# A change to a kernel

A Trainium2 kernel in raw Bass for eight cores. Each change is traced through the code before it is run; then its result is given, and at the end why.

## The inputs

From the reference program:

~~~python
kernel_name = 'mk_vit_tower_postln_d2_tok_img1024_r4_f86a9c'
~~~

The reference program's inputs, by name, type and shape, before any split over the cores:

~~~text
x: float32 [32, 3, 96, 96]
L0_tok_W: float32 [256, 768]
L0_tok_b: float32 [256]
L0_tok_cls_token: float32 [1, 1, 256]
L0_tok_pos_embedding: float32 [1, 37, 256]
L0_attn_q_heads: float32 [256, 256]
L0_attn_k_heads: float32 [256, 256]
L0_attn_v_heads: float32 [256, 256]
L0_attn_output_proj: float32 [256, 256]
L0_ffn_Wr: float32 [8, 256]
L0_ffn_We: float32 [8, 256, 256]
L1_attn_w_q: float32 [16, 64, 256]
L1_attn_w_k: float32 [16, 64, 256]
L1_attn_w_v: float32 [16, 64, 256]
L1_attn_w_o: float32 [1024, 256]
L1_ffn_w_gate: float32 [1024, 256]
L1_ffn_w_up: float32 [1024, 256]
L1_ffn_w_down: float32 [256, 1024]
~~~

## The kernel

This version passes the check below. Parts that the changes do not touch are left out, as marked.

~~~python
from contextlib import ExitStack
import numpy as np
import concourse.bass as bass
from concourse import mybir
F32 = mybir.dt.float32
F32R = mybir.dt.float32r
BF16 = mybir.dt.bfloat16
U32 = mybir.dt.uint32
ALU = mybir.AluOpType
ACT = mybir.ActivationFunctionType
AX = mybir.AxisListType
B, SIDE, PATCH, CH = 32, 96, 16, 3
CORES, PAIRS = 8, 2
PER_SIDE = SIDE // PATCH
S = PER_SIDE * PER_SIDE + 1
IMG = B // CORES // PAIRS
IMAGES = PAIRS * IMG
SLOT = 64
GT = SLOT * (IMG - 1) + S
T = IMAGES * S
TS = IMAGES * SLOT
D = 256
PD = CH * PATCH * PATCH
KP = PD // 128
KD = D // 128
# ... lines 26 to 30 left out
KO = W1 // 128
# ... lines 32 to 34 left out
KF = FF // 128
EPS = 1e-5
# ... lines 37 to 45 left out
ROWS = IMG * CAP
# ... lines 47 to 50 left out
ROUND = 1.5 * 2.0 ** 23
C_MASK, C_BEFORE = 128, 128 + S
# ... lines 53 to 56 left out
C_CLS = C_POS + KD * S
# ... lines 58 to 61 left out
FILLINGS = (
    ("tok", 0, 0), ("tok", 1, 1), ("k0", 0, 3), ("q0", 0, 2), ("s0", 0, 4, 5), ("s0", 1, 6, 7), ("v0", 0, 0),
    ("pt0", 0, 2, 3), ("pt0", 1, 4, 5), ("o0", 0, 7), ("o0", 1, 0), ("y0", 0, 1), ("t0", 0, 2), ("y0", 1, 6), ("t0", 1, 3),
    ("h1t", 0, 4), ("h1t", 1, 5), ("logit", 0, 7), ("logit", 1, 0), ("acc", 0, 2), ("acc", 1, 3), ("place", 0, 1),
    ("xs", 0, 4, 5), ("ye", 0, 6), ("ye", 1, 7), ("gt", 0, 0), ("gt", 1, 1), ("wsum", 0, 4),
# ... lines 67 to 76 stand in the diff
    ctx = ExitStack()
    with ctx:
        def sb(name, shape, dt=F32):
            return ctx.enter_context(nc.sbuf_tensor(name, shape, dt))
        def of_pairs(name, shape, dt=F32):
            return [sb(f"{name}_{g}", shape, dt) for g in range(PAIRS)]
        def sem(name):
            return ctx.enter_context(nc.semaphore(name))
        cst = sb("cst", [128, C_ALL])
        ident = cst[:, 0:128]
        mask_f = cst[0:GT, C_MASK:C_MASK + S]
# ... lines 88 to 91 left out
        pos_t = cst[:, C_POS:C_POS + KD * S].rearrange("p (k s) -> p k s", k=KD)
# ... lines 93 to 97 left out
        mask_b = sb("mask_b", [GT, S], BF16)
        ones = sb("ones", [128, 128])
        ones_b = sb("ones_b", [128, 128], BF16)
        few_ones = sb("few_ones", [128, 32], BF16)
        spare = sb("spare", [128, 1])
# ... lines 103 to 108 stand in the diff
        q1 = space_xw[:, 0:8 * T].rearrange("p (k t) -> p k t", k=8)
        k1 = space_xw[:, 8 * T:16 * T].rearrange("p (k t) -> p k t", k=8)
        space_w0 = sb("space_w0", [128, KD * 4 * D])
# ... lines 112 to 117 left out
        space_vo = sb("space_vo", [128, KD * W1 + KO * D])
        v1w_raw, o1w_raw = space_vo[:, 0:KD * W1], space_vo[:, KD * W1:KD * W1 + KO * D]
# ... lines 120 to 122 left out
        o1w_t = o1w_raw.rearrange("p (k n) -> p k n", k=KO)
# ... lines 124 to 130 left out
        wmean = sb("wmean", [128, 3])
        winv = sb("winv", [128, 3])
        gu_sq = sb("gu_sq", [128, 1])
        gu_size = sb("gu_size", [128, 1])
        h0t = sb("h0t", [128, KD, TS])
        q0, k0_of = sb("q0", [128, KD, T]), sb("k0_of", [128, 2, KD, T])
        v0 = sb("v0", [128, IMAGES, HP, 2 * (D0 + 1)])
        p = [sb(f"p_{b}", [GT, 16, SLOT]) for b in range(2)]
        pt = sb("pt", [GT, 16, 2 * SLOT])
# ... lines 140 to 142 left out
        rsum = of_pairs("rsum", [GT, H])
        o0 = of_pairs("o0", [GT, D])
        o0t = of_pairs("o0t", [128, KD, GT])
        h1 = of_pairs("h1", [GT, D])
        h1t = of_pairs("h1t", [128, KD, GT])
        slot_of = sb("slot_of", [GT, PAIRS, E, CAP])
        spread = sb("spread", [GT, PAIRS, E, PLACES])
        spread_t = of_pairs("spread_t", [128, 2, GT])
        xs = sb("xs", [128, PAIRS, KD, E, PLACES])
        ys = of_pairs("ys", [128, 2, D])
# ... lines 153 to 163 left out
        gates = sb("gates", [GT, PAIRS, E])
        h3 = of_pairs("h3", [GT, D])
        h2 = of_pairs("h2", [GT, D])
# ... lines 167 to 174 stand in the diff
        xscale = of_pairs("xscale", [GT, 1])
        xstep2 = of_pairs("xstep2", [GT, 1])
        hstep = of_pairs("hstep", [GT, 1])
        hstep127 = of_pairs("hstep127", [GT, 1])
        hleast = of_pairs("hleast", [GT, 1])
        xqt = of_pairs("xqt", [128, KD, GT], BF16)
        relu, hid, hidr, xr, z2 = [], [], [], [], []
        for space in (space_qk1, space_vo):
# ... lines 183 to 185 left out
            xr.append(space[0:GT, 3072:3328])
            z2.append(space[0:GT, 3328:3584])
        hmax = of_pairs("hmax", [GT, 1])
        hsize = of_pairs("hsize", [GT, 1])
        hscale = of_pairs("hscale", [GT, 1])
        ystep = of_pairs("ystep", [GT, 1])
        xgu = of_pairs("xgu", [GT, 1])
        yunit = of_pairs("yunit", [GT, 1])
        hqt = of_pairs("hqt", [128, KF, GT], BF16)
        res = of_pairs("res", [128, D])
        stats = of_pairs("stats", [GT, 4, 6])
        mv = of_pairs("mv", [GT, 4, 2])
        var_eps = of_pairs("var_eps", [GT, 4])
        rstd = of_pairs("rstd", [GT, 4])
# ... lines 200 to 206 stand in the diff
        v1w_hi_ready, v1w_lo_ready = sem("v1w_hi_ready"), sem("v1w_lo_ready")
        whole_h2t, h2t_ready = sem("whole_h2t"), sem("h2t_ready")
        o1t_ready = sem("o1t_ready")
        nmax_ready, p_exp = [sem("nmax0_ready"), sem("nmax1_ready")], [sem("p0_exp"), sem("p1_exp")]
        psums_ready, pshare_ready, p_shared = sem("psums_ready"), sem("pshare_ready"), sem("p_shared")
        pt_even, pt_odd = [sem("pt0_even"), sem("pt1_even")], [sem("pt0_odd"), sem("pt1_odd")]
        ys_ready = [sem("ys0_ready"), sem("ys1_ready")]
        spread_ready = sem("spread_ready")
        out_done = sem("out_done")
        pos_ready = sem("pos_ready")
        ones_ready, ones_b_ready = sem("ones_ready"), sem("ones_b_ready")
        tables_ready = sem("tables_ready")
        v0_ones = sem("v0_ones")
        wabs_ready, wmean_ready = sem("wabs_ready"), sem("wmean_ready")
# ... lines 221 to 230 stand in the diff
        esum_ready, share_ready = sem("esum_ready"), sem("share_ready")
        gate1_ready, gate2_ready = sem("gate1_ready"), sem("gate2_ready")
        cmax_ready, cmax127_ready, xstep_ready, xscale_ready = sem("cmax_ready"), sem("cmax127_ready"), sem("xstep_ready"), sem("xscale_ready")
        hstep127_ready, hleast_ready = sem("hstep127_ready"), sem("hleast_ready")
        xstep2_ready, hstep_ready = sem("xstep2_ready"), sem("hstep_ready")
        xr_ready = sem("xr_ready")
# ... lines 237 to 242 stand in the diff
        def half_banks(kind, n):
            b = BANKS_OF[kind, n][0]
            return psum[0:GT, b:b + 2, 0:4 * PAIRS * S].rearrange("p j (x s) -> p j x s", s=S)
        def score_rows(b):
            return p[b][:, :, 0:S].rearrange("p (z x) s -> p z x s", z=2)
        def drained_when(kind, n):
            if kind == "k0":
                return drained[kind], 2
            if kind in ("v0", "xs"):
# ... lines 252 to 257 stand in the diff
                return h2_ready, n + 1
            if kind == "gu":
                return (relu_ready, hid_ready)[n % 2], n // 2 + 1
            if kind == "wsum":
                return wmean_ready, n + 1
            if kind == "ot1":
                return o1t_ready, 2 * n + 2
            return drained[kind], n + 1
        claimed = []
        holders = {i: [] for i in range(8)}
        def claim(pe, kind, n=0):
            want = FILLINGS[len(claimed)]
            assert want[0:2] == (kind, n), f"{kind} {n} out of order"
            claimed.append((kind, n))
            for held in dict.fromkeys(h for i in want[2:] for h in holders[i]):
                if held[0] in ("pt0", "pt1"):
                    pe.wait_ge(pt_even[int(held[0][2])], held[1] + 1)
                    pe.wait_ge(pt_odd[int(held[0][2])], held[1] + 1)
                else:
                    pe.wait_ge(*drained_when(*held))
            for i in want[2:]:
                holders[i] = [(kind, n)]
            return bank_of(kind, n)
        def image(g, a):
            n = IMG * g + a
            return slice(n * S, n * S + S)
        def side(a, n=S):
            return slice(SLOT * a, SLOT * a + n)
        def packed(x):
            return x.rearrange("p (i s) -> p i s", s=SLOT)[:, :, 0:S]
        def tokens(g):
            return slice(g * IMG * SLOT, g * IMG * SLOT + GT)
        def rows(ps, n, width=GT):
            return ps[:, 0:n * width].rearrange("p (k t) -> p k t", k=n)
# ... lines 292 to 305 left out
        def _(sp):
# ... lines 307 to 310 left out
            for i, kind in ((1, "k0"), (0, "q0")):
                c = slice(i * D, (i + 1) * D)
                sp.dma_start(qk0w_t[:, :, c], qk0w[:, :, c]).then_inc(w_in[kind], 16)
# ... lines 314 to 323 left out
            sp.dma_start(ff_raw[2][:, :], wd).then_inc(w_in["down"], 16)
# ... lines 325 to 330 left out
        def _(pe):
            def mm(o, l, r, first=True, last=True):
                return nc.tensor.matmul(o, l, r, start=first, stop=last)
# ... lines 334 to 359 left out
            def project0(kind, at):
                ps = claim(pe, kind)
                pe.wait_ge(w_in[kind], 16)
# ... lines 363 to 368 left out
                last.then_inc(full[kind], 1)
# ... lines 370 to 381 left out
            def masks(layer, b):
                kind = f"s{layer}"
# ... lines 384 to 406 left out
            def p_flip(layer, b):
                kind = f"pt{layer}"
# ... lines 409 to 417 left out
                last.then_inc(full[kind], 1)
# ... lines 419 to 443 left out
            def out0(g):
# ... lines 445 to 448 left out
                last.then_inc(full["y0"], 1)
# ... lines 450 to 465 left out
            def places():
# ... lines 467 to 469 left out
                mm(ps[0:GT, 0:PAIRS * E], before_b[:, :], chosen[:, :, :].rearrange("p g e -> p (g e)")).then_inc(full["place"], 1)
# ... lines 471 to 479 left out
            def spread_flip(g):
                ps = claim(pe, "gt", g)
                pe.wait_ge(spread_ready, IMG)
                flip(ps, spread[:, g, :, :].rearrange("p e x -> p (e x)"), 2).then_inc(full["gt"], 1)
            def experts(g):
# ... lines 485 to 495 left out
                last.then_inc(full["ye"], 1)
            def combine(g):
# ... lines 498 to 501 left out
                last.then_inc(full["acc"], 1)
            def h2_flip(g):
# ... lines 504 to 506 left out
                pe.wait_ge(h2_ready, g + 1)
                flip(ps, h2[g], KD).then_inc(full["h2t"], 1)
# ... lines 509 to 518 left out
            def project1(f):
                ps = claim(pe, "qk1", f)
                pe.wait_ge(w_in["qk1a" if f < 4 else "qk1b"], 16)
                if f == 0:
                    pe.wait_ge(whole_h2t, PAIRS)
                for m in range(2):
                    for k in range(KD):
                        c = (2 * f + m) * 128
                        last = mm(ps[:, m * T:(m + 1) * T].rearrange("p (i s) -> p i s", s=S), qk1w_t[:, k, c:c + 128],
                                  packed(h2t[:, k, :]), k == 0, k == KD - 1)
                last.then_inc(full["qk1"], 1)
            def mix1(b):
                claim(pe, "ot1", b)
                pe.wait_ge(pt_even[1], b + 1)
                pe.wait_ge(pt_odd[1], b + 1)
                for g in range(PAIRS):
                    pe.wait_ge(drained["v1"], 2 * g + b + 1)
                    for i in range(4):
                        for z in range(2):
                            for a in range(IMG):
                                k, y = 2 * z + i // 2, i % 2
                                c = (PAIRS * k + g) * S
                                h = 8 * b + i + 4 * z
# ... lines 542 to 560 stand in the diff
                    keep_warm(WARM_NORM, ps)
                pe.wait_ge(xr_ready, g + 1)
                flip(ps, xr[g], KD).then_inc(full["xqt"], 1)
            def gate_up(g, u):
                ps = claim(pe, "gu", 4 * g + u)
# ... lines 566 to 569 left out
                for k in range(KD):
                    last = mm(ps[0:GT, :], xqt[g][:, k, :], w[:, k, (u // 2) * 512:(u // 2) * 512 + 512], k == 0, k == KD - 1)
                last.then_inc(full["gu"], 1)
            def hidr_flip(g, u):
                ps = claim(pe, "hqt", 2 * g + u)
# ... lines 575 to 578 left out
                flip(ps, hidr[g][:, 512 * u:512 * u + 512], 4).then_inc(full["hqt"], 1)
            def down(g):
                ps = claim(pe, "down", g)
# ... lines 582 to 588 stand in the diff
                ps = claim(pe, "wsum", i)
                pe.wait_ge(ones_ready, 1)
                pe.wait_ge(wabs_ready, 2 * i + 2)
                for half in range(2):
                    last = mm(ps[:, 0:1], ones[:, :], wabs[:, 2 * i + half:2 * i + half + 1], half == 0, half == 1)
                last.then_inc(full["wsum"], 1)
            pe.wait_ge(ones_b_ready, 2)
            warm_up()
            embed()
# ... lines 598 to 604 stand in the diff
            scores0(1)
            values0()
            p_flip(0, 0)
# ... lines 608 to 645 left out
            scores1(1)
            p_flip(1, 0)
            values1(1, 0)
# ... lines 649 to 664 stand in the diff
            xr_flip(1)
            keep_warm(2, banks[6])
            for u in GU_ORDER[1]:
                gate_up(1, u)
            keep_warm(8, banks[6])
            hidr_flip(0, 0)
# ... lines 671 to 679 stand in the diff
            def copy(o, i, scale=1.0):
                return nc.scalar.activation(o, i, ACT.Copy, scale=scale)
            def keep_q0():
                act.wait_ge(full["q0"], 1)
                copy(q0[:, :, :], rows(bank_of("q0"), KD, T), D0 ** -0.5).then_inc(drained["q0"], 1)
            def keep_v0(t):
                act.wait_ge(full["v0"], 1)
                act.wait_ge(v0_ones, 1)
                r = side(t, SLOT)
                copy(v0[r, :, :, t * (D0 + 1):t * (D0 + 1) + D0],
                     bank_of("v0")[r, :].rearrange("p (i h d) -> p i h d", i=IMAGES, h=HP)).then_inc(drained["v0"], 1)
            def exponentials(layer, b):
                act.wait_ge(drained[f"s{layer}"], b + 1)
                nc.scalar.activation(p[b][:, :, 0:S], p[b][:, :, 0:S], ACT.Exp).then_inc(p_exp[layer], 1)
            def keep_pt(layer, b):
                act.wait_ge(full[f"pt{layer}"], b + 1)
                copy(pt_of(b, 0), pt_ps(layer, b, 0)).then_inc(pt_even[layer], 1)
            def keep_o0t(g):
                act.wait_ge(full["t0"], g + 1)
                copy(o0t[g][:, :, :], rows(bank_of("t0", g), KD)).then_inc(drained["t0"], 1)
            def keep_h1t(g):
                act.wait_ge(full["h1t"], g + 1)
                copy(h1t[g][:, :, :], rows(bank_of("h1t", g), KD)).then_inc(drained["h1t"], 1)
            def keep_xs():
                act.wait_ge(full["xs"], 1)
                act.wait_ge(rest_ready, 2)
                copy(xs_of(0), xs_ps(0)).then_inc(drained["xs"], 1)
            def keep_spread(g):
                act.wait_ge(full["gt"], g + 1)
                copy(spread_t[g][:, :, :], rows(bank_of("gt", g), 2)).then_inc(drained["gt"], 1)
            def keep_ys():
                act.wait_ge(full["ye"], 1)
                copy(ys[0][:, :, :], bank_of("ye", 0).rearrange("p (u d) -> p u d", u=2)).then_inc(ys_ready[0], 1)
            def keep_h2t(g):
                act.wait_ge(full["h2t"], g + 1)
                ps = rows(bank_of("h2t", g), KD)
                copy(h2t[:, :, tokens(g)], ps).then_inc(whole_h2t, 1)
                copy(h2t_hi[g][:, :, :], ps).then_inc(drained["h2t"], 1)
# ... lines 718 to 722 left out
            def keep_v1(g, u):
                act.wait_ge(full["v1"], 2 * g + u + 1)
                ps = bank_of("v1", 2 * g + u)
                copy(v1[g][:, 512 * u:512 * u + 512], ps[0:GT, :]).then_inc(drained["v1"], 1)
            def keep_o1t(b):
                act.wait_ge(full["ot1"], b + 1)
                act.wait_ge(rest_ready, 4)
                copy(o1t_of(b, 0), ot1_ps(b, 0)).then_inc(o1t_ready, 1)
            def v1w_high(j):
                act.wait_ge(w_in["v1"], 16)
                c = slice(1024 * j, 1024 * j + 1024)
                copy(v1w_part[0][:, c], v1w_raw[:, c]).then_inc(v1w_hi_ready, 1)
# ... lines 735 to 737 left out
            def size_sum(i, half):
                act.wait_ge(w_in[("gate", "up", "down")[i]], 16)
# ... lines 740 to 742 left out
            def ternary_round(i, half):
                act.wait_ge(winv_ready, i + 1)
                x = ff_raw[i][:, 1024 * half:1024 * half + 1024]
                nc.scalar.activation(x, x, ACT.Identity, scale=winv[:, i:i + 1], bias=magic_t[:, :]).then_inc(wround, 1)
            def relu_gate(g, half):
                act.wait_ge(full["gu"], 4 * g + GU_ORDER[g].index(2 * half) + 1)
                nc.scalar.activation(relu[g][:, half, :], bank_of("gu", 4 * g + 2 * half)[0:GT, :], ACT.Relu).then_inc(relu_ready, 1)
# ... lines 750 to 752 left out
            def round_h(g, half):
                act.wait_ge(hscale_ready, g + 1)
                act.wait_ge(hid_ready, 2 * g + half + 1)
# ... lines 756 to 764 stand in the diff
            exponentials(0, 1)
            keep_pt(0, 0)
            keep_pt(0, 1)
# ... lines 768 to 804 left out
            ternary_round(1, 1)
            keep_o1t(0)
            keep_pt(1, 1)
# ... lines 808 to 824 stand in the diff
                for k in range(KD):
                    dve.wait_ge(full["tok"], k + 1)
                    nc.vector.tensor_tensor(packed(h0t[:, k, :]), bank_of("tok", k)[:, 0:T].rearrange("p (i s) -> p i s", s=S),
                                            pos_t[:, k:k + 1, :].to_broadcast([128, IMAGES, S]), ALU.add).then_inc(drained["tok"], 1)
            def keep_k0_of(par):
                dve.wait_ge(full["k0"], 1)
                nc.vector.tensor_scalar(k0_of[:, par, :, :], rows(bank_of("k0"), KD, T), half_of[:, par:par + 1], None,
                                        ALU.mult).then_inc(drained["k0"], 1)
            def keep_v0(t):
                dve.wait_ge(full["v0"], 1)
                r = side(t, SLOT)
                nc.vector.tensor_copy(v0[r, :, :, t * (D0 + 1):t * (D0 + 1) + D0],
                                      bank_of("v0")[r, :].rearrange("p (i h d) -> p i h d", i=IMAGES, h=HP)).then_inc(drained["v0"], 1)
            def row_max(layer, b):
                dve.wait_ge(full[f"s{layer}"], b + 1)
                nc.vector.tensor_reduce(nmax[b][:, :, :], half_banks(f"s{layer}", b), AX.X, ALU.max, negate=True).then_inc(nmax_ready[layer], 1)
                dve.wait_ge(nmax_ready[layer], b + 1)
                nc.vector.tensor_tensor(score_rows(b), half_banks(f"s{layer}", b),
                                        nmax[b][:, :, :].unsqueeze(3).to_broadcast([GT, 2, 8, S]), ALU.add).then_inc(drained[f"s{layer}"], 1)
# ... lines 844 to 846 left out
            def share_rows(b):
                dve.wait_ge(p_exp[1], b + 1)
                nc.vector.tensor_reduce(psums[b][:, :], p[b][:, :, 0:S], AX.X, ALU.add).then_inc(psums_ready, 1)
# ... lines 850 to 852 left out
                nc.vector.tensor_tensor(p[b][:, :, 0:S], p[b][:, :, 0:S], pshare[b][:, :].unsqueeze(2).to_broadcast([GT, 16, S]),
                                        ALU.mult).then_inc(p_shared, 1)
            def normalise0(g):
                dve.wait_ge(full["o0"], g + 1)
                ps = bank_of("o0", g)[0:GT, 0:H * (D0 + 1)].rearrange("p (h d) -> p h d", h=H)
                nc.vector.reciprocal(rsum[g][:, :], ps[:, :, D0]).then_inc(rsum_ready, 1)
                dve.wait_ge(rsum_ready, g + 1)
# ... lines 860 to 877 stand in the diff
                variance(g, 0, bank_of("y0", g)[0:GT, 0:D])
            def norm0_back(g):
                standardise(g, 0, h1[g][:, :], bank_of("y0", g)[0:GT, 0:D]).then_inc(h1_ready, 1)
# ... lines 881 to 883 left out
            def h2t_low(g):
                dve.wait_ge(drained["h2t"], g + 1)
                nc.vector.tensor_tensor(h2t_lo[g][:, :, :], h2t[:, :, tokens(g)], h2t_hi[g][:, :, :].bitcast(F32),
                                        ALU.subtract).then_inc(h2t_ready, 1)
            def v1w_low(j):
                c = slice(1024 * j, 1024 * j + 1024)
                dve.wait_ge(v1w_hi_ready, j + 1)
                nc.vector.tensor_tensor(v1w_part[1][:, c], v1w_raw[:, c], v1w_part[0][:, c].bitcast(F32), ALU.subtract).then_inc(v1w_lo_ready, 1)
            def keep_ys():
                dve.wait_ge(full["ye"], 2)
                nc.vector.tensor_copy(ys[1][:, :, :], bank_of("ye", 1).rearrange("p (u d) -> p u d", u=2)).then_inc(ys_ready[1], 1)
            def keep_o1t(b):
                dve.wait_ge(full["ot1"], b + 1)
                nc.vector.tensor_copy(o1t_of(b, 1), ot1_ps(b, 1)).then_inc(o1t_ready, 1)
            def choose_top(g):
                dve.wait_ge(full["logit"], g + 1)
                dve.nop(nofuse=True)
                nc.vector.max(top[:, g, :], bank_of("logit", g)[0:GT, 0:E]).then_inc(top_ready, 1)
            def choose_places(g):
                dve.wait_ge(top_ready, g + 1)
                dve.nop(nofuse=True)
                nc.vector.max_index(top_at[:, g, :], top[:, g, :], bank_of("logit", g)[0:GT, 0:E]).then_inc(drained["logit"], 1)
            def choose_rows():
                nc.vector.tensor_tensor(gap[:, :], top[:, :, 1], top[:, :, 0], ALU.subtract).then_inc(gap_ready, 1)
# ... lines 908 to 913 left out
                nc.vector.tensor_tensor(chosen[:, :, :], onehot[:, :, 0, :], onehot[:, :, 1, :], ALU.add).then_inc(chosen_ready, 1)
            def gate_sums():
# ... lines 916 to 918 left out
                nc.vector.tensor_scalar(esum[:, :], egap[:, :], 1.0, None, ALU.add).then_inc(esum_ready, 1)
                nc.vector.tensor_tensor(gate1[:, :, :], onehot[:, :, 1, :], over_experts(egap), ALU.mult).then_inc(gate1_ready, 1)
# ... lines 921 to 923 left out
                nc.vector.tensor_tensor(gate2[:, :, :], gate1[:, :, :], onehot[:, :, 0, :], ALU.add).then_inc(gate1_ready, 1)
                dve.wait_ge(share_ready, 1)
                dve.wait_ge(gate1_ready, 2)
                nc.vector.tensor_tensor(gates[:, :, :], gate2[:, :, :], over_experts(share), ALU.mult).then_inc(gate2_ready, 1)
            def slots():
                dve.wait_ge(full["place"], 1)
                place = bank_of("place")[0:GT, 0:PAIRS * E].rearrange("p (g e) -> p g e", g=PAIRS)
                nc.vector.tensor_tensor(slot_of[:, :, :, :], place.unsqueeze(3).to_broadcast([GT, PAIRS, E, CAP]),
                                        place_of.unsqueeze(1).unsqueeze(1).to_broadcast([GT, PAIRS, E, CAP]), ALU.is_equal).then_inc(drained["place"], 1)
            def spread_gates():
                dve.wait_ge(gate2_ready, 1)
                dve.wait_ge(drained["place"], 1)
                dve.wait_ge(rest_ready, 1)
                for a in range(IMG):
                    nc.vector.tensor_tensor(spread[side(a), :, :, CAP * a:CAP * a + CAP], slot_of[side(a), :, :, :],
                                            gates[side(a), :, :].unsqueeze(3).to_broadcast([S, PAIRS, E, CAP]), ALU.mult).then_inc(spread_ready, 1)
            def norm1_front(g):
                dve.wait_ge(full["acc"], g + 1)
# ... lines 942 to 969 stand in the diff
            def hidden(g, half):
                dve.wait_ge(full["gu"], 4 * g + GU_ORDER[g].index(2 * half + 1) + 1)
                dve.wait_ge(relu2_ready, 2 * g + half + 1)
                nc.vector.tensor_tensor(hid[g][:, half, :], relu[g][:, half, :], bank_of("gu", 4 * g + 2 * half + 1)[0:GT, :], ALU.mult).then_inc(hid_ready, 1)
            def hidden_size(g):
                dve.wait_ge(hid_ready, 2 * g + 2)
                nc.vector.tensor_reduce(hmax[g][:, :], hid[g].rearrange("p u n -> p (u n)"), AX.X, ALU.max,
                                        apply_absolute_value=True).then_inc(hmax_ready, 1)
            def h_scale(g):
                dve.wait_ge(hmax_ready, g + 1)
                dve.wait_ge(hleast_ready, g + 1)
                nc.vector.tensor_scalar(hsize[g][:, :], hmax[g][:, :], 1.0 / 127.0, hleast[g][:, :], ALU.mult, ALU.max).then_inc(hsize_ready, 1)
                dve.wait_ge(hsize_ready, g + 1)
                nc.vector.reciprocal(hscale[g][:, :], hsize[g][:, :]).then_inc(hscale_ready, 1)
            def round_h(g, half):
                dve.wait_ge(hscale_ready, g + 1)
                c = slice(half * 512, half * 512 + 512)
                nc.vector.tensor_scalar(hidr[g][:, c], hid[g][:, half, :], hscale[g][:, :], ROUND, ALU.mult, ALU.add).then_inc(hidr_ready_v, 1)
# ... lines 988 to 1006 stand in the diff
            def ternary_mean(i):
                dve.wait_ge(full["wsum"], i + 1)
                nc.vector.tensor_scalar(wmean[:, i:i + 1], bank_of("wsum", i)[:, 0:1], 1.0 / (D * FF), EPS, ALU.mult, ALU.max).then_inc(wmean_ready, 1)
            def ternary_inverse(i):
                dve.wait_ge(wmean_ready, i + 1)
                nc.vector.reciprocal(winv[:, i:i + 1], wmean[:, i:i + 1]).then_inc(winv_ready, 1)
            def gu_sizes():
# ... lines 1014 to 1020 stand in the diff
                dve.wait_ge(wclip, i + 1)
                nc.vector.tensor_scalar(wq[:, i, :], wq[:, i, :], -1.0, None, ALU.max).then_inc(wq_ready, 1)
            nc.vector.memset(few_ones[:, :], 1.0).then_inc(ones_b_ready, 1)
            nc.vector.memset(ones_b[:, :], 1.0).then_inc(ones_b_ready, 1)
# ... lines 1025 to 1030 stand in the diff
                nc.vector.memset(v0[side(t), :, :, c:c + 1], 1.0).then_inc(v0_ones, 1)
            dve.wait_ge(w_in["const"], 16)
            for k in range(KD):
                nc.vector.tensor_scalar(pos_t[:, k, 1:S], pos_t[:, k, 1:S], tokb_t[:, k:k + 1], None, ALU.add).then_inc(pos_ready, 1)
                nc.vector.tensor_scalar(pos_t[:, k, 0:1], pos_t[:, k, 0:1], cls_t[:, k:k + 1], None, ALU.add).then_inc(pos_ready, 1)
            nc.vector.tensor_copy(ident_b[:, :], ident).then_inc(tables_ready, 1)
            nc.vector.tensor_copy(before_b[:, :], before_f).then_inc(tables_ready, 1)
            nc.vector.tensor_copy(mask_b[:, :], mask_f).then_inc(tables_ready, 1)
# ... lines 1039 to 1042 left out
            dve.wait_ge(rest_ready, 6)
# ... lines 1044 to 1084 left out
            keep_pt(1, 1)
            ternary_mean(2)
            ternary_inverse(2)
# ... lines 1088 to 1102 stand in the diff
            keep_xqt(1)
            hidden(0, 1)
            hidden_size(0)
            h_scale(0)
            hidden(1, 0)
            hidden(1, 1)
# ... lines 1109 to 1122 stand in the diff
                norm3_back(g)
# ... lines 1124 to 1132 stand in the diff
                pool.wait_ge(xstep_ready, g + 1)
                times(xstep2[g][:, :], xstep[g][:, :], xstep[g][:, :]).then_inc(xstep2_ready, 1)
                times(xgu[g][:, :], xstep[g][:, :], gu_size[0:GT, :]).then_inc(xgu_ready, 1)
# ... lines 1136 to 1139 left out
                nc.gpsimd.tensor_scalar(hstep127[g][:, :], hstep[g][:, :], 127.0 / EPS, None, ALU.mult).then_inc(hstep127_ready, 1)
                times(yunit[g][:, :], hstep[g][:, :], wmean[0:GT, 2:3]).then_inc(yunit_ready, 1)
                pool.wait_ge(hstep127_ready, g + 1)
                nc.gpsimd.tensor_tensor(hleast[g][:, :], hstep127[g][:, :], mone[0:GT, :], ALU.pow).then_inc(hleast_ready, 1)
            def y_step(g):
                pool.wait_ge(hsize_ready, g + 1)
                pool.wait_ge(yunit_ready, g + 1)
                nc.gpsimd.tensor_tensor(ystep[g][:, :], hsize[g][:, :], yunit[g][:, :], ALU.mult).then_inc(ystep_ready, 1)
            nc.gpsimd.memset(ones[:, :], 1.0).then_inc(ones_ready, 1)
            nc.gpsimd.memset(h0t[:, :, :].rearrange("p k (i s) -> p (k i) s", s=SLOT)[:, :, S:SLOT], 0.0).then_inc(gaps_ready, 1)
            nc.gpsimd.memset(v0[:, :, :, :], 0.0).then_inc(v0_ones, 1)
            nc.gpsimd.memset(pt[:, :, GT:], 1.0).then_inc(gaps_ready, 1)
            nc.gpsimd.memset(spread[:, :, :, :], 0.0).then_inc(rest_ready, 1)
            nc.gpsimd.memset(xs[:, :, :, :, ROWS:], 0.0).then_inc(rest_ready, 1)
# ... lines 1154 to 1159 stand in the diff
            deviation(0, 0)
            deviation(1, 0)
            for g in range(PAIRS):
                deviation(g, 1)
# ... lines 1164 to 1171 stand in the diff
            deviation(0, 3)
            deviation(1, 3)
_ORDER = ["consts", "xw", "qk0w", "v0w", "o0w", "we", "qk1w", "v1w", "o1w", "wg", "wu", "wd"]
def kernel(**inputs):
# ... lines 1176 to 1178 left out
    def rows(w, k):
        return np.ascontiguousarray(w.reshape(k, 128, -1).transpose(1, 0, 2))
    patches = a["x"].reshape(B, CH, PER_SIDE, PATCH, PER_SIDE, PATCH).transpose(0, 2, 4, 1, 3, 5).reshape(B, S - 1, PD)
    xs = np.zeros((B, S, PD), patches.dtype)
    xs[:, 1:] = patches
    xp = xs.reshape(CORES, T, KP, 128).transpose(0, 3, 2, 1)
    tokw = rows(a["L0_tok_W"].T, KP)
    t = np.arange(GT)
    used = t % SLOT < S
    same = (t[:, None] // SLOT == t[None, :] // SLOT) & used[:, None] & used[None, :]
    s = np.arange(S)
    consts = np.zeros((128, C_ALL), np.float32)
    consts[:, 0:128] = np.eye(128)
    consts[:GT, C_MASK:C_MASK + S] = np.where(used[:, None] & (s[None, :] > t[:, None] % SLOT), MASKED, 0.0)
# ... lines 1193 to 1198 left out
    consts[:, C_POS:C_POS + KD * S] = a["L0_tok_pos_embedding"].reshape(S, KD, 128).transpose(2, 1, 0).reshape(128, -1)
# ... lines 1200 to 1236 left out
~~~

## The check

Each version is built for the chip and then run in the instruction-level simulator with its race detector on. The run must end, and the outputs must be finite and agree with the reference within bounds. A version can fail by a data race, a semaphore race, a deadlock, NaN or inf, wrong values, a read of memory that it has not written, or a refusal by the build. The simulator fills memory that was never written with NaN and refuses most reads of bytes that still belong to an earlier tile. The race detector takes semaphore waits and drains, with what follows from them, as order. Queue order serves between TensorE's matmuls and transposes, except in the row-tile case below; on another engine it does not order a compute instruction's write after an earlier compute instruction's read, whatever the distance. It also counts as data races, when nothing orders them, two engines on one PSUM bank and 32-partition quadrant, reads included; two matmuls from different row tiles of one tiling mode into one bank and quadrant; and two Pool instructions in which different Q7 cores both read or both write the same 16 partitions, the cores being counted from each operand's start partition. A wait on an engine's compute instruction covers its earlier compute instructions. Most reads of SBUF or PSUM bytes last written under another tensor's name are refused, padding included.

## Change 1, to the kernel above

~~~diff
--- before.py
+++ after.py
@@ -67,10 +67,10 @@
     ("h2t", 0, 6), ("v1", 0, 7), ("h2t", 1, 5), ("v1", 1, 0),
     ("qk1", 0, 4), ("qk1", 1, 1), ("qk1", 2, 2), ("qk1", 3, 3), ("s1", 0, 6, 7), ("wsum", 1, 0), ("qk1", 4, 5), ("qk1", 5, 4),
     ("qk1", 6, 0), ("qk1", 7, 1), ("s1", 1, 2, 3), ("pt1", 0, 6, 7), ("v1", 2, 4), ("v1", 3, 5), ("ot1", 0, 0, 1),
-    ("pt1", 1, 2, 3), ("y1", 0, 6), ("y1", 1, 7), ("wsum", 2, 4), ("ot1", 1, 4, 5),
+    ("pt1", 1, 2, 3), ("wsum", 2, 4), ("y1t", 0, 6), ("y1t", 1, 7), ("ot1", 1, 4, 5), ("y1", 0, 6), ("y1", 1, 7),
     ("xqt", 0, 0), ("gu", 0, 1), ("gu", 1, 2), ("gu", 2, 3), ("gu", 3, 4), ("xqt", 1, 5),
-    ("gu", 4, 0), ("gu", 6, 7), ("gu", 5, 1), ("gu", 7, 2), ("hqt", 0, 3), ("hqt", 1, 4), ("hqt", 2, 5), ("hqt", 3, 0),
-    ("down", 0, 1), ("down", 1, 7))
+    ("gu", 4, 0), ("gu", 6, 7), ("gu", 5, 1), ("gu", 7, 2), ("hqt", 0, 3), ("hqt", 1, 4), ("down", 0, 1), ("hqt", 2, 5), ("hqt", 3, 0),
+    ("down", 1, 7))
 BANKS_OF = {f[0:2]: f[2:] for f in FILLINGS}
 KINDS = list(dict.fromkeys(f[0] for f in FILLINGS))
 def vit_tower(nc, consts, xw, qk0w, v0w, o0w, we, qk1w, v1w, o1w, wg, wu, wd, out):
@@ -103,6 +103,7 @@
         mhalf = sb("mhalf", [128, 1])
         mone = sb("mone", [128, 1])
         magic_t = sb("magic_t", [128, 1])
+        nmagic_t = sb("nmagic_t", [128, 1])
         space_xw = sb("space_xw", [128, KP * (T + D)])
         xw_t = space_xw[:, :].rearrange("p (k n) -> p k n", k=KP)
         x_in, tokw_t = xw_t[:, :, 0:T], xw_t[:, :, T:T + D]
@@ -167,8 +168,10 @@
         h2t = sb("h2t", [128, KD, TS])
         h2t_hi = of_pairs("h2t_hi", [128, KD, GT], F32R)
         h2t_lo = of_pairs("h2t_lo", [128, KD, GT], F32R)
+        y1t = sb("y1t", [128, KD, IMAGES * SLOT])
         o1t = sb("o1t", [128, KO, IMAGES * SLOT])
-        centred = of_pairs("centred", [GT, D])
+        lack = of_pairs("lack", [GT, D])
+        nh3 = of_pairs("nh3", [GT, D])
         cmax = of_pairs("cmax", [GT, 1])
         cmax127 = of_pairs("cmax127", [GT, 1])
         xstep = of_pairs("xstep", [GT, 1])
@@ -200,7 +203,7 @@
         psum = ctx.enter_context(nc.psum_tensor("psum", [128, 8, 512], F32))
         banks = [psum[:, i, :] for i in range(8)]
         full = {k: sem("full_" + k) for k in KINDS}
-        drained = {k: sem("drained_" + k) for k in KINDS if k not in ("y0", "gu", "wsum", "acc", "ot1", "pt0", "pt1", "ye")}
+        drained = {k: sem("drained_" + k) for k in KINDS if k not in ("y0", "gu", "wsum", "acc", "ot1", "pt0", "pt1", "ye", "hqt")}
         gaps_ready, rest_ready = sem("gaps_ready"), sem("rest_ready")
         w_in = {k: sem("in_" + k) for k in
                 ["xw0", "xw1", "xw2", "xw3", "const", "q0", "k0", "v0", "o0", "we0", "we1", "we2", "we3", "qk1a", "qk1b", "v1", "o1", "gate", "up", "down"]}
@@ -221,10 +224,10 @@
         winv_ready, gu_sq_ready, gu_size_ready = sem("winv_ready"), sem("gu_sq_ready"), sem("gu_size_ready")
         wround, wclip, wq_ready = sem("wround"), sem("wclip"), sem("wq_ready")
         rsum_ready = sem("rsum_ready")
-        ln_stats = [sem(f"ln_stats{i}") for i in range(4)]
-        ln_var = [sem(f"ln_var{i}") for i in range(4)]
-        ln_shift = [sem(f"ln_shift{i}") for i in range(4)]
-        ln_rstd = [sem(f"ln_rstd{i}") for i in range(4)]
+        ln_stats = sem("ln_stats")
+        ln_var = sem("ln_var")
+        ln_shift = sem("ln_shift")
+        ln_rstd = sem("ln_rstd")
         h1_ready, h2_ready, h3_ready, out_ready = sem("h1_ready"), sem("h2_ready"), sem("h3_ready"), sem("out_ready")
         top_ready, atf_ready = sem("top_ready"), sem("atf_ready")
         onehot_ready, chosen_ready, gap_ready, egap_ready = sem("onehot_ready"), sem("chosen_ready"), sem("gap_ready"), sem("egap_ready")
@@ -237,6 +240,8 @@
         relu_ready, relu2_ready, hid_ready = sem("relu_ready"), sem("relu2_ready"), sem("hid_ready")
         hmax_ready, hsize_ready, hscale_ready = sem("hmax_ready"), sem("hsize_ready"), sem("hscale_ready")
         xgu_ready, yunit_ready, ystep_ready = sem("xgu_ready"), sem("yunit_ready"), sem("ystep_ready")
+        nh3_ready = sem("nh3_ready")
+        hqt_ready, hqt_ready_v = sem("hqt_ready"), sem("hqt_ready_v")
         hidr_ready, hidr_ready_v = sem("hidr_ready"), sem("hidr_ready_v")
         def bank_of(kind, n=0):
             return banks[BANKS_OF[kind, n][0]]
@@ -252,6 +257,8 @@
                 return drained[kind], 2
             if kind == "ye":
                 return ys_ready[n], 1
+            if kind == "hqt":
+                return (hqt_ready_v, 1) if n == 3 else (hqt_ready, n + 1)
             if kind == "y0":
                 return h1_ready, n + 1
             if kind == "acc":
@@ -542,19 +549,22 @@
                                 last = mm(psum[64 * y:64 * y + 64, BANKS_OF["ot1", b][a], c:c + S], v1[g][side(a), D1 * h:D1 * h + D1],
                                           pt[side(a), 8 * b + PAIRS * k + g, side(y)])
                 last.then_inc(full["ot1"], 1)
-            def residual1(g):
-                ps = claim(pe, "y1", g)
-                pe.wait_ge(h2_ready, g + 1)
-                mm(ps[0:GT, 0:D], ident[0:GT, 0:GT], h2[g][:, :], True, False)
-            def out1(g, start, stop):
-                ps = bank_of("y1", g)
+            def out1(m, start, stop):
                 if start == 0:
+                    claim(pe, "y1t", m)
                     pe.wait_ge(w_in["o1"], 16)
                 pe.wait_ge(o1t_ready, 2 * (start // 4) + 2)
+                ps = bank_of("y1t", m)[:, 0:T].rearrange("p (i s) -> p i s", s=S)
                 for k in range(start, stop):
-                    last = mm(ps[0:GT, 0:D], o1t[:, k, IMG * SLOT * g:IMG * SLOT * g + GT], o1w_t[:, k, :], False, k == KO - 1)
+                    last = mm(ps, o1w_t[:, k, m * 128:(m + 1) * 128], packed(o1t[:, k, :]), k == 0, k == KO - 1)
                 if stop == KO:
-                    last.then_inc(full["y1"], 1)
+                    last.then_inc(full["y1t"], 1)
+            def y1_flip(g):
+                ps = claim(pe, "y1", g)
+                pe.wait_ge(drained["y1t"], KD)
+                for m in range(KD):
+                    last = nc.tensor.transpose(ps[0:GT, m * 128:(m + 1) * 128], y1t[:, m, tokens(g)], ident)
+                last.then_inc(full["y1"], 1)
             def xr_flip(g):
                 ps = claim(pe, "xqt", g)
                 if g == 0:
@@ -582,7 +592,7 @@
                 pe.wait_ge(wq_ready, 3)
                 for k in range(KF):
                     if k % 4 == 0:
-                        pe.wait_ge(drained["hqt"], 2 * g + k // 4 + 1)
+                        pe.wait_ge(*drained_when("hqt", 2 * g + k // 4))
                     last = mm(ps[0:GT, 0:D], hqt[g][:, k, :], down_q[:, k, :], k == 0, k == KF - 1)
                 last.then_inc(full["down"], 1)
             def sum_sizes(i):
@@ -598,7 +608,7 @@
             keep_warm(WARM_Q, banks[7])
             project0("k0", D)
             project0("q0", 0)
-            pe.wait_ge(tables_ready, 6)
+            pe.wait_ge(tables_ready, 7)
             masks(0, 0)
             masks(0, 1)
             scores0(0)
@@ -649,16 +659,15 @@
             values1(1, 1)
             mix1(0)
             p_flip(1, 1)
-            residual1(0)
-            residual1(1)
             sum_sizes(2)
             out1(0, 0, 4)
             out1(1, 0, 4)
             mix1(1)
             out1(0, 4, KO)
             out1(1, 4, KO)
+            y1_flip(0)
+            y1_flip(1)
             xr_flip(0)
-            pe.wait_ge(drained["y1"], 1)
             for u in GU_ORDER[0]:
                 gate_up(0, u)
             keep_warm(2, banks[6])
@@ -671,9 +680,9 @@
             keep_warm(2, banks[6])
             hidr_flip(0, 1)
             keep_warm(2, banks[6])
+            down(0)
             hidr_flip(1, 0)
             hidr_flip(1, 1)
-            down(0)
             down(1)
         @block.scalar
         def _(act):
@@ -756,9 +765,24 @@
                 c = slice(half * 512, half * 512 + 512)
                 nc.scalar.activation(hidr[g][:, c], hid[g][:, half, :], ACT.Identity, scale=hscale[g][:, :],
                                      bias=magic_t[0:GT, :]).then_inc(hidr_ready, 1)
+            def lack_of(g):
+                act.wait_ge(ln_var, 4 + g + 1)
+                nc.scalar.activation(lack[g][:, :], bank_of("y1", g)[0:GT, 0:D], ACT.Identity, scale=-1.0,
+                                     bias=mv[g][:, 2, 0:1]).then_inc(drained["y1"], 1)
+            def scale_lack(g):
+                act.wait_ge(drained["y1"], g + 1)
+                act.wait_ge(ln_rstd, 4 + g + 1)
+                copy(nh3[g][:, :], lack[g][:, :], rstd[g][:, 2:3]).then_inc(nh3_ready, 1)
+            def keep_h3(g):
+                act.wait_ge(nh3_ready, g + 1)
+                copy(h3[g][:, :], nh3[g][:, :], -1.0).then_inc(h3_ready, 1)
+            def keep_hqt(g, u):
+                act.wait_ge(full["hqt"], 2 * g + u + 1)
+                nc.scalar.activation(hqt[g][:, 4 * u:4 * u + 4, :], rows(bank_of("hqt", 2 * g + u), 4), ACT.Identity,
+                                     bias=nmagic_t[:, :]).then_inc(hqt_ready, 1)
             act.wait_ge(ones_ready, 1)
             nc.scalar.activation(spare[:, :], ones[:, 0:1], ACT.Exp)
-            act.wait_ge(tables_ready, 6)
+            act.wait_ge(tables_ready, 7)
             keep_q0()
             exponentials(0, 0)
             keep_v0(0)
@@ -808,17 +832,26 @@
             ternary_round(2, 0)
             ternary_round(2, 1)
             keep_o1t(1)
+            lack_of(0)
+            scale_lack(0)
+            lack_of(1)
+            scale_lack(1)
             relu_gate(0, 0)
             square_gate(0, 0)
             relu_gate(0, 1)
             square_gate(0, 1)
+            keep_h3(0)
             relu_gate(1, 0)
             relu_gate(1, 1)
             square_gate(1, 0)
             square_gate(1, 1)
             round_h(0, 0)
             round_h(0, 1)
+            keep_hqt(0, 0)
+            keep_hqt(0, 1)
             round_h(1, 1)
+            keep_h3(1)
+            keep_hqt(1, 0)
         @block.vector
         def _(dve):
             def keep_h0t():
@@ -860,18 +893,18 @@
                 nc.vector.tensor_tensor(o0[g][:, :].rearrange("p (h d) -> p h d", h=H), ps[:, :, 0:D0],
                                         rsum[g][:, :].unsqueeze(2).to_broadcast([GT, H, D0]), ALU.mult).then_inc(drained["o0"], 1)
             def variance(g, i, src):
-                nc.vector.bn_stats(stats[g][:, i, :], src).then_inc(ln_stats[i], 1)
-                dve.wait_ge(ln_stats[i], g + 1)
+                nc.vector.bn_stats(stats[g][:, i, :], src).then_inc(ln_stats, 1)
+                dve.wait_ge(ln_stats, 2 * i + g + 1)
                 dve.nop(nofuse=True)
-                nc.vector.bn_aggr(mv[g][:, i, :], stats[g][:, i, :]).then_inc(ln_var[i], 1)
+                nc.vector.bn_aggr(mv[g][:, i, :], stats[g][:, i, :]).then_inc(ln_var, 1)
                 shifted(g, i)
             def shifted(g, i):
-                dve.wait_ge(ln_var[i], g + 1)
+                dve.wait_ge(ln_var, 2 * i + g + 1)
                 dve.nop(nofuse=True)
-                nc.vector.tensor_scalar(var_eps[g][:, i:i + 1], mv[g][:, i, 1:2], EPS, None, ALU.add).then_inc(ln_shift[i], 1)
+                nc.vector.tensor_scalar(var_eps[g][:, i:i + 1], mv[g][:, i, 1:2], EPS, None, ALU.add).then_inc(ln_shift, 1)
             def standardise(g, i, dst, src):
-                dve.wait_ge(ln_var[i], g + 1)
-                dve.wait_ge(ln_rstd[i], g + 1)
+                dve.wait_ge(ln_var, 2 * i + g + 1)
+                dve.wait_ge(ln_rstd, 2 * i + g + 1)
                 return nc.vector.tensor_scalar(dst, src, mv[g][:, i, 0:1], rstd[g][:, i:i + 1], ALU.subtract, ALU.mult)
             def norm0_front(g):
                 dve.wait_ge(full["y0"], g + 1)
@@ -942,28 +975,35 @@
                 variance(g, 1, bank_of("acc", g)[0:GT, 0:D])
             def norm1_back(g):
                 standardise(g, 1, h2[g][:, :], bank_of("acc", g)[0:GT, 0:D]).then_inc(h2_ready, 1)
+            def keep_y1t(m):
+                dve.wait_ge(full["y1t"], m + 1)
+                dve.wait_ge(whole_h2t, PAIRS)
+                dve.wait_ge(rest_ready, 7)
+                nc.vector.tensor_tensor(packed(y1t[:, m, :]), bank_of("y1t", m)[:, 0:T].rearrange("p (i s) -> p i s", s=S),
+                                        packed(h2t[:, m, :]), ALU.add).then_inc(drained["y1t"], 1)
             def norm2_stats(g):
                 dve.wait_ge(full["y1"], g + 1)
-                variance(g, 2, bank_of("y1", g)[0:GT, 0:D])
-            def norm2_centre(g):
-                dve.wait_ge(ln_var[2], g + 1)
-                nc.vector.tensor_scalar(centred[g][:, :], bank_of("y1", g)[0:GT, 0:D], mv[g][:, 2, 0:1], None, ALU.subtract).then_inc(drained["y1"], 1)
+                nc.vector.bn_stats(stats[g][:, 2, :], bank_of("y1", g)[0:GT, 0:D]).then_inc(ln_stats, 1)
+            def norm2_var(g):
+                dve.wait_ge(ln_stats, 4 + g + 1)
+                dve.nop(nofuse=True)
+                nc.vector.bn_aggr(mv[g][:, 2, :], stats[g][:, 2, :]).then_inc(ln_var, 1)
+                shifted(g, 2)
             def norm2_size(g):
                 dve.wait_ge(drained["y1"], g + 1)
-                nc.vector.tensor_reduce(cmax[g][:, :], centred[g][:, :], AX.X, ALU.max, apply_absolute_value=True).then_inc(cmax_ready, 1)
+                nc.vector.tensor_reduce(cmax[g][:, :], lack[g][:, :], AX.X, ALU.max, apply_absolute_value=True).then_inc(cmax_ready, 1)
                 dve.wait_ge(cmax_ready, g + 1)
-                nc.vector.tensor_scalar(cmax127[g][:, :], cmax[g][:, :], 1.0 / 127.0, None, ALU.mult).then_inc(cmax127_ready, 1)
+                nc.vector.tensor_scalar(cmax127[g][:, :], cmax[g][:, :], -1.0 / 127.0, None, ALU.mult).then_inc(cmax127_ready, 1)
             def norm2_back(g):
-                dve.wait_ge(ln_rstd[2], g + 1)
+                dve.wait_ge(ln_rstd, 4 + g + 1)
                 dve.wait_ge(cmax127_ready, g + 1)
-                nc.vector.tensor_scalar(xstep[g][:, :], cmax127[g][:, :], rstd[g][:, 2:3], EPS / 127.0, ALU.mult, ALU.max).then_inc(xstep_ready, 1)
-                nc.vector.tensor_scalar(h3[g][:, :], centred[g][:, :], rstd[g][:, 2:3], None, ALU.mult).then_inc(h3_ready, 1)
+                nc.vector.tensor_scalar(xstep[g][:, :], cmax127[g][:, :], rstd[g][:, 2:3], -EPS / 127.0, ALU.mult, ALU.min).then_inc(xstep_ready, 1)
                 dve.wait_ge(xstep_ready, g + 1)
                 nc.vector.reciprocal(xscale[g][:, :], xstep[g][:, :]).then_inc(xscale_ready, 1)
             def round_x(g):
                 dve.wait_ge(xscale_ready, g + 1)
-                dve.wait_ge(h3_ready, g + 1)
-                nc.vector.tensor_scalar(xr[g], h3[g][:, :], xscale[g][:, :], ROUND, ALU.mult, ALU.add).then_inc(xr_ready, 1)
+                dve.wait_ge(nh3_ready, g + 1)
+                nc.vector.tensor_scalar(xr[g], nh3[g][:, :], xscale[g][:, :], ROUND, ALU.mult, ALU.add).then_inc(xr_ready, 1)
             def keep_xqt(g):
                 dve.wait_ge(full["xqt"], g + 1)
                 nc.vector.tensor_scalar(xqt[g][:, :, :], rows(bank_of("xqt", g), KD), ROUND, 127.0, ALU.subtract, ALU.min).then_inc(drained["xqt"], 1)
@@ -988,19 +1028,20 @@
             def keep_hqt(g, u):
                 dve.wait_ge(full["hqt"], 2 * g + u + 1)
                 nc.vector.tensor_scalar(hqt[g][:, 4 * u:4 * u + 4, :], rows(bank_of("hqt", 2 * g + u), 4), ROUND, 127.0,
-                                        ALU.subtract, ALU.min).then_inc(drained["hqt"], 1)
+                                        ALU.subtract, ALU.min).then_inc(hqt_ready_v, 1)
             def norm3_sum(g):
                 dve.wait_ge(full["down"], g + 1)
                 dve.wait_ge(ystep_ready, g + 1)
+                dve.wait_ge(h3_ready, g + 1)
                 nc.vector.scalar_tensor_tensor(z2[g], bank_of("down", g)[0:GT, 0:D], ystep[g][:, :], h3[g][:, :],
                                                ALU.mult, ALU.add).then_inc(drained["down"], 1)
             def norm3_stats(g):
                 dve.wait_ge(drained["down"], g + 1)
-                nc.vector.bn_stats(stats[g][:, 3, :], z2[g]).then_inc(ln_stats[3], 1)
+                nc.vector.bn_stats(stats[g][:, 3, :], z2[g]).then_inc(ln_stats, 1)
             def norm3_var(g):
-                dve.wait_ge(ln_stats[3], g + 1)
+                dve.wait_ge(ln_stats, 6 + g + 1)
                 dve.nop(nofuse=True)
-                nc.vector.bn_aggr(mv[g][:, 3, :], stats[g][:, 3, :]).then_inc(ln_var[3], 1)
+                nc.vector.bn_aggr(mv[g][:, 3, :], stats[g][:, 3, :]).then_inc(ln_var, 1)
                 shifted(g, 3)
             def norm3_back(g):
                 standardise(g, 3, res[g][0:GT, :], z2[g]).then_inc(out_ready, 1)
@@ -1014,7 +1055,7 @@
                 dve.wait_ge(wmean_ready, 2)
                 nc.vector.tensor_tensor(gu_sq[:, :], wmean[:, 0:1], wmean[:, 0:1], ALU.mult).then_inc(gu_sq_ready, 1)
                 dve.wait_ge(gu_sq_ready, 1)
-                nc.vector.tensor_tensor(gu_size[:, :], gu_sq[:, :], wmean[:, 1:2], ALU.mult).then_inc(gu_size_ready, 1)
+                nc.vector.tensor_scalar(gu_size[:, :], gu_sq[:, :], wmean[:, 1:2], -1.0, ALU.mult, ALU.mult).then_inc(gu_size_ready, 1)
             def ternary_keep(i):
                 dve.wait_ge(wround, 2 * i + 2)
                 nc.vector.tensor_scalar(wq[:, i, :], ff_raw[i][:, :], ROUND, 1.0, ALU.subtract, ALU.min).then_inc(wclip, 1)
@@ -1025,6 +1066,7 @@
             nc.vector.memset(magic_t[:, :], ROUND).then_inc(tables_ready, 1)
             nc.vector.memset(mhalf[:, :], -0.5).then_inc(tables_ready, 1)
             nc.vector.memset(mone[:, :], -1.0).then_inc(tables_ready, 1)
+            nc.vector.memset(nmagic_t[:, :], -ROUND).then_inc(tables_ready, 1)
             dve.wait_ge(v0_ones, 1)
             for t in range(KD):
                 c = t * (D0 + 1) + D0
@@ -1088,15 +1130,17 @@
             ternary_keep(1)
             keep_o1t(1)
             ternary_keep(2)
+            keep_y1t(0)
+            keep_y1t(1)
             norm2_stats(0)
-            norm2_centre(0)
+            norm2_var(0)
+            norm2_stats(1)
             norm2_size(0)
+            norm2_var(1)
             norm2_back(0)
             round_x(0)
-            norm2_stats(1)
+            norm2_size(1)
             keep_xqt(0)
-            norm2_centre(1)
-            norm2_size(1)
             norm2_back(1)
             round_x(1)
             hidden(0, 0)
@@ -1109,14 +1153,11 @@
             hidden_size(1)
             h_scale(1)
             round_h(1, 0)
-            keep_hqt(0, 0)
-            keep_hqt(0, 1)
-            keep_hqt(1, 0)
+            norm3_sum(0)
             keep_hqt(1, 1)
-            norm3_sum(0)
             norm3_stats(0)
+            norm3_var(0)
             norm3_sum(1)
-            norm3_var(0)
             norm3_stats(1)
             norm3_var(1)
             for g in range(PAIRS):
@@ -1124,9 +1165,9 @@
         @block.gpsimd
         def _(pool):
             def deviation(g, i):
-                pool.wait_ge(ln_shift[i], g + 1)
+                pool.wait_ge(ln_shift, 2 * i + g + 1)
                 pool.nop(nofuse=True)
-                nc.gpsimd.tensor_tensor(rstd[g][:, i:i + 1], var_eps[g][:, i:i + 1], mhalf[0:GT, :], ALU.pow).then_inc(ln_rstd[i], 1)
+                nc.gpsimd.tensor_tensor(rstd[g][:, i:i + 1], var_eps[g][:, i:i + 1], mhalf[0:GT, :], ALU.pow).then_inc(ln_rstd, 1)
             def h_steps(g):
                 def times(o, i, j):
                     return nc.gpsimd.tensor_tensor(o, i, j, ALU.mult)
@@ -1154,6 +1195,7 @@
             for b in range(2):
                 nc.gpsimd.memset(p[b][:, :, S:], 0.0).then_inc(rest_ready, 1)
             nc.gpsimd.memset(o1t[:, :, :].rearrange("p k (i s) -> p (k i) s", s=SLOT)[:, :, S:], 0.0).then_inc(rest_ready, 1)
+            nc.gpsimd.memset(y1t[:, :, :].rearrange("p k (i s) -> p (k i) s", s=SLOT)[:, :, S:], 0.0).then_inc(rest_ready, 1)
             for g in range(PAIRS):
                 nc.gpsimd.memset(res[g][:, :], 0.0).then_inc(rest_ready, 1)
             pool.wait_ge(tables_ready, 3)
@@ -1164,8 +1206,8 @@
             pool.wait_ge(gu_size_ready, 1)
             pool.wait_ge(wmean_ready, 3)
             deviation(0, 2)
+            deviation(1, 2)
             h_steps(0)
-            deviation(1, 2)
             h_steps(1)
             y_step(0)
             y_step(1)
~~~

### Trace

**Step 1, the hunks in order.**
- FILLINGS: adds `y1t` 0/1 on banks 6/7, moves `wsum` 2 and `y1`, and puts `down` 0 before `hqt` 2.
- Buffers: adds `nmagic_t`, `y1t`, `lack` and `nh3`; drops `centred`.
- Semaphores: `drained` loses `hqt`. The four ln lists become four single semaphores. `nh3_ready`, `hqt_ready` and `hqt_ready_v` are new, and `drained_when` gets an `hqt` branch.
- PE: `out1(m,…)` yields transposed output, `y1_flip` replaces `residual1`, the wait on `drained["y1"]` goes, `down(0)` moves earlier, and the `tables_ready` wait becomes 7.
- ACT: adds `lack_of`, `scale_lack`, `keep_h3` and `keep_hqt`.
- DVE: adds `keep_y1t`, splits `norm2_stats`/`norm2_var`, makes `xstep` and `gu_size` negative, and reorders the tail.
- Pool: adds the `y1t` gap memset and moves `deviation(1, 2)` up.

**Step 2, claims against FILLINGS.** The calls run mix1(0), p_flip(1,1), sum_sizes(2), out1(0,0,4), out1(1,0,4), mix1(1), y1_flip(0), y1_flip(1). The list reads ot1 0, pt1 1, wsum 2, y1t 0, y1t 1, ot1 1, y1 0, y1 1, which agrees. The claim sits in `if start == 0`, so the second halves claim nothing. The tail hqt 0, hqt 1, down 0, hqt 2, hqt 3, down 1 also agrees.

**Step 3, holders.** y1t 0/1 on banks 6/7 wait for `pt_even[1]`, `pt_odd[1]` ≥ 1. y1 0 waits `drained["y1t"]` ≥ 1 and then `pe.wait_ge(drained["y1t"], KD)`, which is 2. down 0 on bank 1 follows gu 5: `hid_ready` ≥ 3, from `hidden(1, 0)`. hqt 2 on bank 5 follows xqt 1, hqt 3 on bank 0 follows gu 4 (`relu_ready` ≥ 3), and down 1 on bank 7 follows gu 6 (`relu_ready` ≥ 4). Every count is reachable.

**Step 4, does the removed PE wait expose bank 6?** `keep_warm(2, banks[6])` follows gate_up(0,…), and lack_of(0) reads that bank. Before it, xr_flip(0) waits `xr_ready` 1. round_x(0) waits `nh3_ready` 1, and scale_lack(0) waits `drained["y1"]` 1. DVE's bn_stats of the bank precedes `ln_var` 5, on which lack_of(0) waits. The chain orders both readers before the warm matmuls.

**Step 5, ACT against DVE on y1 banks.** lack_of(1) waits `ln_var` ≥ 6, after norm2_stats(1) and its bn_aggr. DVE reads `y1` from neither bank afterwards, since norm2_size reads `lack`. No collision on bank 6 or 7 remains.

**Step 6, merged ln semaphores.** DVE alone raises `ln_stats`, `ln_var` and `ln_shift`; Pool alone raises `ln_rstd`. With i = 0 and 1 taking counts 1 to 4, norm2_stats(0) makes 5, then norm2_var(0) waits 5, and norm2_stats(1) makes 6. norm3_stats(0) makes 7 and norm3_var(0) waits 7; the last is 8. Pool goes (0,0), (1,0), (0,1), (1,1), (0,2), (1,2), (0,3), (1,3), which fits 2i+g+1. The DVE calls for i = 0 and 1 are left out, but Pool's own order needs that sequence.

**Step 7, table and rest counts.** DVE memsets raise `tables_ready` to 4 with nmagic, and three copies bring 7. ACT waits 7 before using `nmagic_t`. Pool's wait for 3 still covers magic, mhalf and mone. `rest_ready` runs spread 1, xs 2, p 3 and 4, o1t 5, y1t 6, res 7 and 8. keep_y1t waits 7, past y1t. Could res[1] be overwritten by its memset late? norm3_back(1) waits `ln_rstd` 8, a later Pool instruction, which covers it.

**Step 8, y1t bytes.** keep_y1t writes slot columns 0:37 of four images, and the memset writes 37:64. y1_flip reads `tokens(g)`, columns 0:101 or 128:229, so every byte is written. The gap rows come out 0, and `-EPS/127.0` with min keeps xstep away from zero there. No NaN arises.

**Step 9, matmul shapes.** out1 uses o1w_t [128,128] and packed o1t [128,4,37] into 148 fp32 columns of one bank, start at k = 0 only. mix1(1) between the halves uses banks 4 and 5, so no `first_mm` clears the open group (the Trainium skill's PSUM page: only that bank). y1_flip puts two 128-column fp32 transposes in one bank; nothing accumulates, so clearing bits is harmless.

**Step 10, reuse of space_vo.** Does `xr[1]`, columns 3072:3328, overwrite o1w_t k = 4 while PE reads it? DVE waits `full["y1t"]` 2 in keep_y1t(1), raised by the last out1, long before round_x(1). relu[1] follows `full["gu"]`. Ordered.

**Step 11, signs.** lack = mean − y and nh3 = −h3. xstep is negative, so xscale is negative and xr = h3·|scale| + ROUND. xgu = negative xstep times negative gu_size, positive; xstep2 is positive. The hstep line is left out; as the product of those two it stays positive. yunit, ystep and h3 = −nh3 then keep the old signs. keep_hqt on ACT omits the min at 127, but |hid|·hscale is at most 127 up to rounding and rounds to 127.

**Step 12, deadlock walk.** ACT: lack_of(0) needs DVE's norm2_var(0). scale_lack(0) needs Pool (0,2). lack_of(1) needs norm2_var(1), which follows norm2_size(0), needing only lack_of(0). Pool (1,2) needs `ln_shift` 6, reached before norm2_back(0), so h_steps(0) is not blocked in a ring. ACT keep_hqt(0,·) needs hidr_flip(0,·), then round_h(1,1) releases hidr_flip(1,1). DVE norm3_sum(0) needs down(0), which needs `hqt_ready` 2 and nothing later from DVE. keep_hqt(1,1) then feeds down(1) through `hqt_ready_v`, and keep_hqt(1,0) gives `hqt_ready` 3. No ring closes.

**Step 13, legality and space.** Semaphores fall by 12 + 1 and rise by 5. y1t takes 2 KiB and nh3 2 KiB; the total cannot be formed. scale_lack gives Copy a [GT,1] scale; the ScalarE page allows scale as a per-partition pointer. keep_y1t has one PSUM input and one SBUF input. norm3_sum now waits `h3_ready`, covering ACT's write.

**Step 14, weighing.** No fault was found. The riskiest new access is the warm-up write to bank 6 without its own wait; `dve.wait_ge(nh3_ready, g + 1)` ahead of xr closes it. Residual doubt lies in hidden lines, the Copy with a pointer scale, and SBUF size. The forecast is a pass.

Verdict before the run: it passes the check (chance of passing: 86 in 100).

### Result

The version passed the check. It also gave the right result on a Trainium2 chip.

## Why change 1 passed

A near version failed with a semaphore race:

~~~text
SemaphoreRace: PE (I-933) waits for semaphore $243 hqt1_ready >= 1, which can be met by Activation (I-1095) (incremented it to 1) and also by DVE (I-1380) (incremented it to 2): on hardware the wait may pass after either.
~~~

From that version to this one:

~~~diff
--- before.py
+++ after.py
@@ -242,5 +242,5 @@
         xgu_ready, yunit_ready, ystep_ready = sem("xgu_ready"), sem("yunit_ready"), sem("ystep_ready")
         nh3_ready = sem("nh3_ready")
-        hqt_ready = [sem("hqt0_ready"), sem("hqt1_ready")]
+        hqt_ready, hqt_ready_v = sem("hqt_ready"), sem("hqt_ready_v")
         hidr_ready, hidr_ready_v = sem("hidr_ready"), sem("hidr_ready_v")
         def bank_of(kind, n=0):
@@ -259,5 +259,5 @@
                 return ys_ready[n], 1
             if kind == "hqt":
-                return hqt_ready[n // 2], n % 2 + 1
+                return (hqt_ready_v, 1) if n == 3 else (hqt_ready, n + 1)
             if kind == "y0":
                 return h1_ready, n + 1
@@ -593,5 +593,5 @@
                 for k in range(KF):
                     if k % 4 == 0:
-                        pe.wait_ge(hqt_ready[g], k // 4 + 1)
+                        pe.wait_ge(*drained_when("hqt", 2 * g + k // 4))
                     last = mm(ps[0:GT, 0:D], hqt[g][:, k, :], down_q[:, k, :], k == 0, k == KF - 1)
                 last.then_inc(full["down"], 1)
@@ -780,5 +780,5 @@
                 act.wait_ge(full["hqt"], 2 * g + u + 1)
                 nc.scalar.activation(hqt[g][:, 4 * u:4 * u + 4, :], rows(bank_of("hqt", 2 * g + u), 4), ACT.Identity,
-                                     bias=nmagic_t[:, :]).then_inc(hqt_ready[g], 1)
+                                     bias=nmagic_t[:, :]).then_inc(hqt_ready, 1)
             act.wait_ge(ones_ready, 1)
             nc.scalar.activation(spare[:, :], ones[:, 0:1], ACT.Exp)
@@ -1029,5 +1029,5 @@
                 dve.wait_ge(full["hqt"], 2 * g + u + 1)
                 nc.vector.tensor_scalar(hqt[g][:, 4 * u:4 * u + 4, :], rows(bank_of("hqt", 2 * g + u), 4), ROUND, 127.0,
-                                        ALU.subtract, ALU.min).then_inc(hqt_ready[g], 1)
+                                        ALU.subtract, ALU.min).then_inc(hqt_ready_v, 1)
             def norm3_sum(g):
                 dve.wait_ge(full["down"], g + 1)
~~~

The tightest place is `hqt[1]`, the stationary operand of `down(1)`. `keep_hqt(1, 0)` runs on ACT and `keep_hqt(1, 1)` on DVE, and nothing orders the two completions. `drained_when` keeps them apart: `return (hqt_ready_v, 1) if n == 3 else (hqt_ready, n + 1)`. For n = 0, 1, 2 PE waits for `hqt_ready` 1, 2, 3, which only ACT raises, in its queue order. For n = 3 it waits for `hqt_ready_v` 1, which only DVE raises, once.

The near version gave both engines `hqt_ready[g]`. The message reports PE's wait for `hqt1_ready >= 1` as met by Activation (I-1095) or by DVE (I-1380). The wait at k = 0 wanted ACT's half, `hqt[1][:, 0:4, :]`. DVE's count for `hqt[1][:, 4:8, :]` could have passed it, so `down(1)` might have read an unwritten half; that outcome on a chip is not run. The message shows the fault: a wait for one of two counts, which either of two unordered engines can supply. A wait for both counts is another matter: PE's first wait for `o1t_ready`, for 2, needs ACT's and DVE's increments together, and it stands in the version that passed.

The other moved orders hold too. The warm-up on `banks[6]` follows `xr_ready` 1, behind `nh3_ready` 1 and `drained["y1"]` 1. The merged `ln_stats`, `ln_var` and `ln_shift` are raised in the printed code by DVE only, and `ln_rstd` by Pool only.

The trace in hindsight. The forecast was right. Steps 4, 5, 6 and 12 carried it: bank 6 reuse, the y1 banks between ACT and DVE, single raisers of the ln semaphores, and no closed ring. The weak point is `hqt`: step 12 counts `hqt_ready` 2 and 3 and `hqt_ready_v`, but never asks whether one engine alone raises each, the question that step 6 asks for the ln semaphores. Step 14 names the bank 6 warm-up as the riskiest access instead. Step 6 rests on left-out DVE calls for i = 0 and 1, step 11 on the left-out `hstep` line, and step 13 on a space total that cannot be formed. The pass settles these doubts, and the one about Copy with a pointer scale.

To carry over. When work that raises one semaphore is split between two engines, list for every wait value which engine's increment reaches it. Where a wait wants only part of the increments and two unordered engines can each supply that part, giving each its own semaphore cures it, as here, if each wait names the one whose data is read next. A wait that needs every increment of both engines may share one semaphore.
